# A change to a kernel

A Trainium2 kernel in raw Bass. Each change is traced through the code before it is run; then its result is given, and at the end why.

## The inputs

From the reference program:

~~~python
kernel_name = 'mk_metaformer_d1_conv_nchw384_r4_fc019b'
~~~

The reference program's inputs, by name, type and shape:

~~~text
x: float32 [1, 96, 48, 48]
L0_conv_w_qkv: float32 [288, 96]
L0_conv_b_qkv: float32 [288]
L0_conv_w_dw: float32 [288, 1, 3, 3]
L0_conv_b_dw: float32 [288]
L0_conv_w_proj: float32 [96, 96]
L0_conv_b_proj: float32 [96]
L0_conv_temperature: float32 [8, 1, 1]
L0_conv_a1: float32 [1]
L0_conv_a2: float32 [1]
L0_conv_a3: float32 [1]
L0_conv_a4: float32 [1]
L0_ffn_gate_w: float32 [96, 4]
L0_ffn_gate_b: float32 [4]
L0_ffn_w1: float32 [4, 96, 384]
L0_ffn_b1: float32 [4, 384]
L0_ffn_w2: float32 [4, 384, 96]
L0_ffn_b2: float32 [4, 96]
~~~

## The kernel

This version passes the check below. Parts that the changes do not touch are left out, as marked.

~~~python
import concourse.bass as bass
from concourse import mybir
from contextlib import ExitStack
F32 = mybir.dt.float32
F32R = mybir.dt.float32r
BF16 = mybir.dt.bfloat16
I32 = mybir.dt.int32
ALU = mybir.AluOpType
ACT = mybir.ActivationFunctionType
AX = mybir.AxisListType
C = 96
IMG = 48
TOK = IMG * IMG
POOL = IMG // 2
PIX = POOL * POOL
PAD = POOL + 2
HEADS = 8
DH = C // HEADS
KEEP = (DH // 2, DH * 2 // 3, DH * 3 // 4, DH * 4 // 5)
E = 4
HID = 4 * C
HT = HID // 128
NH = E * HT
CH = 384
NCH = TOK // CH
TPC = CH // 128
NT = TOK // 128
HALF = NCH // 2
NPAIR = NH // 2
LAG = 2
R_A, R_B, R_D = 1.19462228, 0.8408186804293909, 0.3181392240115599
R_UNIT = 8.297690914887248
R_SQ = 1.0 / R_UNIT ** 2
IDLE = {"start": 21, "softmax": 2}
BY_SCALAR = (1, 3, 5)
FIRST = 6
XT_PARTS = (0, 3, 9, 18)
XP = 5
XW = C + E
GO_PARTS = ((0, 0, 3), (2, 3, 9), (3, 9, 18))
BY_VECTOR_2 = (0, 1, 2, 3, 4, 5, 6, 7, 13, 14, 15, 16, 17)
BY_SCALAR_2 = (8, 9, 10, 11, 12)
SCALAR_TILES = {1: (8, 9), 2: (10, 11, 12)}
TURNS_IN_FIRST = ((), (), (), (1,), (2,), (3, 4))
WHOLE = {0: (0, 1, 2, 3, 4), 1: (), NCH - 1: (4, 5)}
EARLY_WHOLE = len(WHOLE[0]) + len(WHOLE[1])
TURN_ORDER = ((0, 0), (1, 0), (1, 1), (0, 1))
PREFILL = ((3,), (4,), (5, 6, 7, 8, 9, 10, 11, 12, 0, 1, 2, 13, 14, 15, 16, 17))
KEPT = 6
TURN_GATES_AT = 0
SECOND_CHUNK = {1: ((0, 0),), 2: ((0, 1),), 3: ((0, 2), (0, 3)), 4: ((1, 0),), 5: ((1, 1),)}
LAST_LOW_AT = 1
HB = 3
BANK = 512
TB = PIX // C
HP = PIX // 2
P_QKV = 0
P_PROJ = P_QKV + 3 * C
P_GATE = P_PROJ + C
P_DW = P_GATE + E
P_SPLIT = P_DW + 27
P_BDW = P_SPLIT
P_PW = P_BDW + 3
P_BPROJ = P_PW + C
P_TEMP = P_BPROJ + 1
P_A = P_TEMP + 1
P_B2 = P_A + 4
P_END = P_B2 + E
K_ID = 0
K_BLK = K_ID + 128
K_TRI = K_BLK + C
K_CEN = K_TRI + DH * DH
K_END = K_CEN + XW
PAIR_ORDER = ((1, 0), (0, 0), (2, 0), (1, 1), (0, 1), (1, 2), (0, 2), (2, 1), (2, 2))
QKV_ORDER = tuple((g, 2 * h + i) for g, h in PAIR_ORDER for i in range(2))
PAIR_BANK = {pair: (0, 2, 6)[i % 3] for i, pair in enumerate(PAIR_ORDER)}
TURNS_AHEAD = {(1, 0): (0, 1), (1, 2): (2, 3), (0, 3): (4,), (1, 4): (5,)}
K_POOLED = 1 + PAIR_ORDER.index((1, 2))
Q_POOLED = 1 + PAIR_ORDER.index((0, 2))
V_POOLED = len(PAIR_ORDER)
Q_TAPS = 3
KNORM_AT = 8
def finished(q):
    return tuple(e for e in range(E) if (HT * e + HT - 1) // 2 == q)
def gated_now(c, p):
    if is_chunk(c, 0):
        return ()
    if is_chunk(c, 1):
        return SECOND_CHUNK.get(p, ())
    if p < LAG:
        return tuple((c - 1, e) for e in finished(p - LAG + NPAIR))
    return tuple((c, e) for e in finished(p - LAG))
def is_kept(c, e):
    return isinstance(c, int) and c * E + e < KEPT
def is_whole(c, p):
    return isinstance(c, int) and p in WHOLE.get(c, ())
def pairs_until(c, p):
    return (divmod(n, NPAIR) for n in range(c * NPAIR + p + 1))
def splits(c, p):
    if isinstance(c, int):
        return sum(not is_whole(d, q) for d, q in pairs_until(c, p))
    return c * NPAIR + p + 1 - EARLY_WHOLE
def no_split_ahead(c, p):
    return isinstance(c, int) and splits(c, p) < 1
def is_chunk(c, n):
    return isinstance(c, int) and c == n
def build(nc, x, xt, par, b1, w1, w2, const, gbias, gates, out):
    ctx = ExitStack()
    with ctx:
        def sb(name, shape, dt=F32):
            return ctx.enter_context(nc.sbuf_tensor(name, shape, dt))
        def sem(name):
            return ctx.enter_context(nc.semaphore(name))
        psum = ctx.enter_context(nc.psum_tensor("psum", [128, 8 * BANK], F32))
        def bank(b, rows=C, cols=BANK, at=0):
            return psum[0:rows, b * BANK + at:b * BANK + at + cols]
        xs = sb("xs", [C, TOK])
        pars = sb("pars", [C + 1, P_END])
        cst = sb("cst", [128, K_END])
# ... lines 120 to 195 left out
        gop = sqj
        y0 = sb("y0", [C, KEPT * CH])
        yg = sb("yg", [C, E * CH])
        x_in = sem("x_in")
        xt_in = [sem(f"xt_in{i}") for i in range(3)]
# ... lines 201 to 231 left out
        l1_done, gelu_done, h_split, l2_done = sem("l1_done"), sem("gelu_done"), sem("h_split"), sem("l2_done")
        gates_out, gb_in = sem("gates_out"), [sem(f"gb_in{e}") for e in range(E)]
        gb0_in = [sem(f"gb0_in{i}") for i in range(2)]
        y_gated, acc_done = sem("y_gated"), sem("acc_done")
        y0_done = sem("y0_done")
        last_l2, last_gated, last_sum = sem("last_l2"), sem("last_gated"), sem("last_sum")
        gcompared = sem("gcompared")
        out_done = sem("out_done")
        block = ctx.enter_context(nc.Block())
        def padded(g):
            return pooled[:, g * PAD * PAD:(g + 1) * PAD * PAD].rearrange("p (a b) -> p a b", b=PAD)
        def tap(g, t, r0=0, rows=POOL):
            dy, dx = divmod(t, 3)
            return padded(g)[:, r0 + dy:r0 + dy + rows, dx:dx + POOL]
        def by_tile(t):
            return t[:, :].rearrange("p (t e) -> p t e", e=E)
        def per_expert(t):
            return t[:, :].unsqueeze(2).broadcast_to([128, NT, E])
        def grid(ap):
            return ap.rearrange("p (a b) -> p a b", b=POOL)
        def turn_bank(i, c):
            if i == 0:
                return 4 + c % 2
            return 5 - c % 2 if c else 2
        def x2_tile(k, n=C, at=0):
            b, t = (7, k) if k < TPC else (4 + (k - TPC) // XP, (k - TPC) % XP)
            return bank(b, 128, n, at=t * XW + at)
        def bank_tiles(b):
            return range(TPC) if b == 7 else range(TPC + (b - 4) * XP, TPC + (b - 3) * XP)
        def wait_normalised(engine, tiles):
            for order, which in ((BY_VECTOR_2, "by_vector"), (BY_SCALAR_2, "by_scalar")):
                last = max((order.index(k) + 1 for k in tiles if k in order), default=0)
                if last:
                    engine.wait_ge(ln[1][which], last)
        def tap_of(t, ap, b):
            dy, dx = divmod(t, 3)
            r = b * POOL // 2 + dy
            return ap[:, :].rearrange("p (a b) -> p a b", b=PAD)[:, r:r + POOL // 2, dx:dx + POOL]
        def x2_views(ap, c):
            px = CH // 4
            xv = cols(xs, c).rearrange("p (n f) -> p n f", f=4)
            return xv, cols(ap, c, px).unsqueeze(2).broadcast_to([C, px, 4])
        def xt_part(i):
            return slice(XT_PARTS[i] * C, XT_PARTS[i + 1] * C)
        def last_half(b):
            return slice(TOK - CH + b * CH // 2, TOK - CH + (b + 1) * CH // 2)
        def cols(ap, c, n=CH):
            return ap[:, bass.ds(c * n, n)]
        @block.sync
        def _(sp):
            for i in range(3):
                sp.dma_start(xT[:, xt_part(i)], xt[:, xt_part(i)]).then_inc(xt_in[i], 16)
            sp.wait_ge(xt_in[2], 16)
            sp.dma_start(w1s[0:C, :].rearrange("p (e h) -> p e h", e=E),
                         w1.rearrange("e d h -> d e h")).then_inc(w1_in, 16)
            sp.dma_start(w1s[C:C + 1, :], b1).then_inc(w1_in, 16)
            sp.dma_start(w2s[:, :].rearrange("p (j d) -> p j d", d=C),
                         w2.rearrange("e (t p) d -> p (e t) d", p=128)).then_inc(w2_in, 16)
            sp.dma_start(xs[:, :], x).then_inc(x_in, 16)
            sp.dma_start(gbs[:, :], gbias).then_inc(gbias_in, 16)
            sp.wait_ge(gT_copied, 1)
            sp.dma_start(gates.rearrange("e (t p) -> t e p", p=128), gateT[:, :]).then_inc(gates_out, 16)
            sp.wait_ge(gates_out, 16)
            for i in range(2):
                sp.dma_start(gb0[:, 2 * i * CH:2 * (i + 1) * CH].rearrange("p (e n) -> p e n", n=CH),
                             gates[2 * i:2 * i + 2, 0:CH].partition_broadcast(C)).then_inc(gb0_in[i], 16)
            for c in range(1, NCH + 1):
                if c < NCH:
                    for e in range(E):
                        if c > 1:
                            sp.wait_ge(y_gated, (c - 1) * E + e + 1)
                        sp.dma_start(cols(gb, e), gates[e, c * CH:(c + 1) * CH].partition_broadcast(C)).then_inc(gb_in[e], 16)
                if c < NCH:
                    sp.wait_ge(acc_done, c * E)
                    sp.dma_start(out[:, (c - 1) * CH:c * CH], cols(xs, c - 1)).then_inc(out_done, 16)
            for b in range(2):
                sp.wait_ge(last_sum, b + 1)
                sp.dma_start(out[:, last_half(b)], xs[:, last_half(b)]).then_inc(out_done, 16)
            sp.wait_ge(out_done, 16 * (NCH + 1))
        @block.gpsimd
        def _(pool):
            def low(dst, src, hi, done):
                return pool.tensor_tensor(dst, src, hi.bitcast(F32), ALU.subtract).then_inc(done, 1)
            pool.memset(pooled[:, :], 0.0).then_inc(ones_set, 1)
            pool.wait_ge(ones_set, 1)
            pool.memset(go[C:C + 1, :], 1.0).then_inc(go_set, 1)
            pool.wait_ge(go_set, 1)
            pool.wait_ge(par_in, 32)
            pool.wait_ge(dw_split, 1)
            low(dw_lo[:, :], pars[0:C, P_DW:P_DW + 27], dw_hi[:, :], dw_split)
            pool.wait_ge(dw_split, 2)
            pool.wait_ge(ident_in, 16)
            def low_diagonal(t):
                pool.tensor_scalar(diag_lo[:, t * C:(t + 1) * C], ident[0:C, 0:C],
                                   dw_lo[:, 9 + t:10 + t].bitcast(F32), None, ALU.mult).then_inc(diag_set, 1)
            for t in range(9):
                low_diagonal(t)
            for t in range(Q_TAPS, 9):
                pool.tensor_scalar(qd_lo[:, t * C:(t + 1) * C], ident[0:C, 0:C],
                                   dw_lo[:, t:t + 1].bitcast(F32), None, ALU.mult).then_inc(qd_set, 1)
            pool.wait_ge(ln[0]["by_vector"], NT - 3 * len(BY_SCALAR))
            pool.wait_ge(w_high, 1)
            low(w1_lo[:, :], w1s[:, :], w1_hi[:, :], w_split)
            pool.wait_ge(w_high, 2)
            low(w2_lo[:, :], w2s[:, :], w2_hi[:, :], w_split)
            pool.wait_ge(kp_split, 1)
            low(kp_lo[:, :], pooled[:, PAD * PAD:2 * PAD * PAD], kp_hi[:, :], kp_split)
            pool.wait_ge(qp_split, 1)
            low(qp_lo[:, :], pooled[:, 0:PAD * PAD], qp_hi[:, :], qp_split)
            pool.wait_ge(x_in, 16)
            pool.wait_ge(x2_prefilled, 1)
            pool.wait_ge(proj_ready, 2)
            pool.wait_ge(raw_taken, 2)
            for c in range(NCH):
                if c == HALF:
                    pool.wait_ge(gate_done, 1)
                xv, pv = x2_views(pr, c)
                pool.tensor_tensor(xv, xv, pv, ALU.add).then_inc(x2_ready, 1)
            pool.wait_ge(x2_ready, NCH)
            for c in range(NCH):
                for e in range(E if c < NCH - 1 else E - 1):
                    pool.wait_ge(y_gated, c * E + e + 1)
                    if e:
                        pool.wait_ge(acc_done, c * E + e)
                    pool.tensor_tensor(cols(xs, c), cols(xs, c), cols(yg, e), ALU.add).then_inc(acc_done, 1)
        @block.scalar
        def _(act):
            act.dma_start(pars[0:C, :], par[0:C, :]).then_inc(par_in, 16)
            act.dma_start(pars[C:C + 1, :], par[C:C + 1, :]).then_inc(par_in, 16)
            act.dma_start(cst[:, 0:K_BLK], const[:, 0:K_BLK]).then_inc(ident_in, 16)
            act.dma_start(cst[:, K_BLK:], const[:, K_BLK:]).then_inc(cst_in, 16)
            act.wait_ge(par_in, 32)
            act.activation(dw_hi[:, :], pars[0:C, P_DW:P_DW + 27], ACT.Copy).then_inc(dw_split, 1)
            act.wait_ge(go_set, 1)
            act.activation(xn_lo[C:C + 1, :], go[C:C + 1, :], ACT.Copy, scale=0.0).then_inc(lastrow_set, 1)
            act.wait_ge(ident_in, 16)
            for t in range(9):
                w = P_DW + 9 + t
                act.activation(diag_hi[:, t * C:(t + 1) * C], ident[0:C, 0:C], ACT.Copy,
                               scale=pars[0:C, w:w + 1]).then_inc(diag_set, 1)
            def normalise(c):
                act.wait_ge(ln[0]["rstd"], 1 if c * TPC < FIRST else 2)
                for k in range(c * TPC, (c + 1) * TPC):
                    act.activation(xnT[:, k * C:(k + 1) * C], xT[:, k * C:(k + 1) * C], ACT.Identity,
                                   scale=seed[:, k:k + 1], bias=nmr[:, k:k + 1]).then_inc(ln[0]["by_scalar"], 1)
            def normalise_x2(k):
                act.activation(xnT[:, k * C:(k + 1) * C], x2_tile(k), ACT.Copy,
                               scale=seed[:, k:k + 1]).then_inc(ln[1]["by_scalar"], 1)
            def copy_turned(c):
                act.wait_ge(ln[0]["turned"], c + 1)
                act.activation(cols(go, c)[0:C], bank(turn_bank(0, c), cols=CH), ACT.Copy).then_inc(xn_copied, 1)
            def take_high(c):
                act.wait_ge(ln[1]["turned"], c + 1)
                act.activation(cols(xn_hi, c)[0:C], bank(turn_bank(1, c), cols=CH), ACT.Copy).then_inc(ln[1]["hi"], 1)
# ... lines 386 to 419 left out
            for b in range(2):
                act.activation(khat[:, b * HP:(b + 1) * HP], qkc[:, PIX + b * HP:PIX + (b + 1) * HP], ACT.Copy,
                               scale=rnorm[:, 1:2]).then_inc(khat_ready, 1)
            for i, (g, b) in enumerate(TURN_ORDER):
                    act.wait_ge(qkT_done, i + 1)
                    act.activation(qkT[:, g * PIX + b * HP:g * PIX + (b + 1) * HP],
                                   bank(2 + 4 * g + b, cols=HP), ACT.Copy).then_inc(qkT_copied, 1)
            act.wait_ge(nmax_done, 1)
            act.activation(ex[:, :], sc[:, :], ACT.Exp, bias=nmax[:, 0:1]).then_inc(exp_done, 1)
            for n, (b, t0, t1) in enumerate(GO_PARTS):
                act.wait_ge(av_done, n + 1)
                px = (t1 - t0) * 32
# ... lines 432 to 437 left out
            def projection(b):
                act.wait_ge(proj_done, b + 1)
                act.activation(pr[:, b * HP:(b + 1) * HP], bank(1 + 2 * b, cols=HP), ACT.Identity,
                               bias=pars[0:C, P_BPROJ:P_BPROJ + 1]).then_inc(proj_ready, 1)
# ... lines 442 to 444 left out
            def gelu(c, p):
# ... lines 446 to 448 left out
                if is_whole(c, p):
                    if not (is_chunk(c, 0) and p < HB):
                        act.wait_ge(l2_done, 2 * (c * NPAIR + p - HB + 1))
                    act.activation(cols(h_whole, p % HB, 2 * CH).rearrange("p (j n) -> p j n", n=CH), src,
                                   ACT.Gelu).then_inc(gelu_done, 1)
                    return
                if not no_split_ahead(c, p - 2):
                    act.wait_ge(h_split, splits(c, p - 2))
                act.wait_ge(l2_done, 2 * (c * NPAIR + p - HB + 1))
# ... lines 458 to 460 left out
            def take_gates():
                act.wait_ge(gT_done, 1)
                act.activation(gateT[:, :], bank(4, NT * E, 128), ACT.Copy).then_inc(gT_copied, 1)
            def keep_outputs(c, q):
                for e in finished(q):
                    if c * E + e < KEPT:
                        act.wait_ge(l2_done, c * NH + (e + 1) * HT)
                        act.activation(cols(y0, c * E + e), bank(7 - e % 2, cols=CH), ACT.Identity,
                                       bias=pars[0:C, P_B2 + e:P_B2 + e + 1]).then_inc(y0_done, 1)
            def chunk(c):
                for p in range(NPAIR):
                    if is_chunk(c, 1) and p == TURN_GATES_AT:
                        take_gates()
                    gelu(c, p)
                    if is_chunk(c, 0):
                        if p == 1:
                            act.wait_ge(raw_taken, 2)
                        for k in SCALAR_TILES.get(p, ()):
                            normalise_x2(k)
                        for d in TURNS_IN_FIRST[p]:
                            take_high(d)
                        if p == 3:
                            act.wait_ge(gsub_done, 1)
                            act.activation(ge[:, :], gs[:, :], ACT.Tanh, scale=0.5).then_inc(gexp_done, 1)
                    if (is_chunk(c, 0) or is_chunk(c, 1)) and p >= LAG:
                        keep_outputs(c, p - LAG)
                    if is_chunk(c, 1):
                        if p == TURN_GATES_AT + 1:
                            take_high(5)
                        if p < LAG:
                            keep_outputs(0, p - LAG + NPAIR)
            chunk(0)
            chunk(1)
            with act.Fori(2, NCH - 1) as c:
                chunk(c)
            chunk(NCH - 1)
        @block.vector
        def _(dve):
            chain = [0]
            def link(ins, beside=None, step=0):
                chain[0] += 1
                ins.then_inc(dve_chain, 1)
                if beside:
                    beside(step)
                dve.wait_ge(dve_chain, chain[0])
            def rsqrt(y, v, nh, t, u, beside=None, out=None, factor=None):
                dve.tensor_scalar(nh, v, -0.5, None, ALU.mult)
                link(dve.tensor_scalar(y.bitcast(I32), v.bitcast(I32), -0.5, 1595932665.0, ALU.mult, ALU.add),
                     beside, 1)
                link(dve.tensor_tensor(t, y, y, ALU.mult), beside, 2)
                link(dve.tensor_tensor(t, t, nh, ALU.mult), beside, 3)
                dve.scalar_tensor_tensor(y, t, R_A, y, ALU.add, ALU.mult)
                link(dve.scalar_tensor_tensor(u, t, R_A, t, ALU.add, ALU.mult), beside, 4)
                if factor is not None:
                    dve.tensor_tensor(out, y, factor, ALU.mult)
                link(dve.scalar_tensor_tensor(t, t, R_A, u, ALU.add, ALU.mult), beside, 5)
                link(dve.scalar_tensor_tensor(u, t, R_B, t, ALU.add, ALU.mult), beside, 6)
                y = y if out is None else out
                return dve.scalar_tensor_tensor(y, u, R_D, y, ALU.add, ALU.mult)
            def low_from_bank(c):
                dve.wait_ge(ln[1]["hi"], c + 1)
                dve.tensor_tensor(cols(xn_lo, c)[0:C], bank(turn_bank(1, c), cols=CH),
                                  cols(xn_hi, c)[0:C].bitcast(F32), ALU.subtract).then_inc(ln[1]["lo"], 1)
            def split(c, p):
                n = c * NPAIR + p
                dve.wait_ge(gelu_done, n + 1)
                dve.wait_ge(l2_done, 2 * (n - HB + 1))
                h = cols(hf, p % 2, 2 * CH)
                hi, lo = cols(h_hi, p % HB, 2 * CH), cols(h_lo, p % HB, 2 * CH)
                dve.tensor_tensor(lo, h, hi.bitcast(F32), ALU.subtract).then_inc(h_split, 1)
            def second_norm():
                moments = mv[:, :].rearrange("p (t k) -> p t k", k=2)
                done = ln[1]["stats"]
                def statistics(k):
                    dve.wait_ge(x2T_done, k + 1 if k == TPC - 1 else (k + XP - TPC) // XP * XP + TPC)
                    dve.bn_stats(stats[:, k * 6:(k + 1) * 6], x2_tile(k)).then_inc(done, 1)
                def normalise(k):
                    dve.tensor_scalar(xnT[:, k * C:(k + 1) * C], x2_tile(k), seed[:, k:k + 1], None,
                                      ALU.mult).then_inc(ln[1]["by_vector"], 1)
                def scale(z, beside):
                    for k in range(z.start, z.stop):
                        dve.wait_ge(done, k + 1)
                        ins = dve.bn_aggr(mv[:, 2 * k:2 * k + 2], stats[:, k * 6:(k + 1) * 6])
                    link(ins, beside, 0)
                    link(dve.tensor_scalar(var[:, z], moments[:, z, 1], 1e-5, R_SQ, ALU.add, ALU.mult))
                    return rsqrt(seed[:, z], var[:, z], nhalf[:, z], newton[:, z], newton2[:, z], beside)
                def beside_first(step):
                    if step >= 2:
                        statistics(TPC + step - 2)
# ... lines 550 to 571 left out
            def first_norm():
                moments = mv[:, :].rearrange("p (t k) -> p t k", k=2)
                done = ln[0]["stats"]
                def statistics(k):
                    if k in XT_PARTS:
                        dve.wait_ge(xt_in[XT_PARTS.index(k)], 16)
                    dve.bn_stats(stats[:, k * 6:(k + 1) * 6], xT[:, k * C:(k + 1) * C]).then_inc(done, 1)
                def normalise(k):
                    dve.tensor_scalar(xnT[:, k * C:(k + 1) * C], xT[:, k * C:(k + 1) * C], mv[:, 2 * k:2 * k + 1],
                                      seed[:, k:k + 1], ALU.subtract, ALU.mult).then_inc(ln[0]["by_vector"], 1)
                def scale(z, beside):
                    for k in range(z.start, z.stop):
                        dve.wait_ge(done, k + 1)
                        ins = dve.bn_aggr(mv[:, 2 * k:2 * k + 2], stats[:, k * 6:(k + 1) * 6])
                    link(ins, beside, 0)
                    link(dve.tensor_scalar(var[:, z], moments[:, z, 1], 1e-6, R_SQ, ALU.add, ALU.mult))
                    link(rsqrt(seed[:, z], var[:, z], nhalf[:, z], newton[:, z], newton2[:, z], beside))
                    dve.scalar_tensor_tensor(nmr[:, z], moments[:, z, 0], -1.0, seed[:, z], ALU.mult,
                                             ALU.mult).then_inc(ln[0]["rstd"], 1)
                def beside_first(step):
                    statistics(FIRST + step)
# ... lines 593 to 600 left out
                for c in (2, 4):
                    for k in range(c * TPC, (c + 1) * TPC):
                        normalise(k)
                    if c == 2:
                        pool(1, 0)
            def pool(g, h):
                dve.wait_ge(qkv_done, 1 + QKV_ORDER.index((g, 2 * h + 1)))
                b = PAIR_BANK[g, h]
                src = psum[0:C, b * BANK:(b + 2) * BANK].rearrange("p (c n) -> p c n", n=BANK)[:, :, 0:CH].rearrange(
                    "p c (a b f) -> p c a b f", b=POOL, f=4)
                dst = padded(g)[:, 1 + 8 * h:9 + 8 * h, 1:1 + POOL].rearrange("p (c a) b -> p c a b", c=2)
                dve.tensor_reduce(dst, src, AX.X, ALU.max).then_inc(pool_done, 1)
            dve.memset(idle_b[:, :].bitcast(F32), 0.0).then_inc(idle_set, 1)
            dve.memset(xn_hi[C:C + 1, :].bitcast(F32), 1.0).then_inc(lastrow_set, 1)
            dve.wait_ge(ones_set, 1)
            first_norm()
            for g, h in PAIR_ORDER[1:]:
                pool(g, h)
            dve.wait_ge(pool_done, V_POOLED)
            def whole_tap(g, t, first, o, done):
                w = pars[0:C, P_DW + 9 * g + t:P_DW + 9 * g + t + 1]
                if first:
                    return dve.tensor_scalar(grid(o), tap(g, t), w, pars[0:C, P_BDW + g:P_BDW + g + 1], ALU.mult,
                                             ALU.add)
                dve.wait_ge(done, t)
                return dve.scalar_tensor_tensor(grid(o), tap(g, t), w, grid(o), ALU.mult, ALU.add)
            def v_tap(t):
                whole_tap(2, t, t == 0, vc[:, :], vtap_done).then_inc(vtap_done if t < 8 else v_ready, 1)
            for t in range(KNORM_AT):
                if t < Q_TAPS:
                    whole_tap(0, t, t == 0, qpart[:, :], qtap_done).then_inc(qtap_done, 1)
                v_tap(t)
            def v_beside(step):
                if KNORM_AT + step < 9:
                    v_tap(KNORM_AT + step)
            dve.wait_ge(ssq_done, 2)
            link(dve.tensor_scalar(n2[:, 1:2], ssq[:, 1:2], ssq[:, 3:4], 1e-24 * R_SQ, ALU.add, ALU.max), v_beside, 0)
            rsqrt(rnorm[:, 1:2], n2[:, 1:2], n2h[:, 1:2], n2t[:, 1:2], n2u[:, 1:2], v_beside).then_inc(knorm_done, 1)
            dve.wait_ge(qtap_done, Q_TAPS)
            for b in range(2):
                dve.wait_ge(qmm_done, b + 1)
                q = qkc[:, b * HP:(b + 1) * HP]
                dve.tensor_tensor(q, bank(b, cols=HP), qpart[:, b * HP:(b + 1) * HP],
                                  ALU.add).then_inc(qconv_done, 1)
                dve.wait_ge(qconv_done, b + 1)
                ins = dve.scalar_tensor_tensor(sqj[:, b * HP:(b + 1) * HP], q, R_SQ, q, ALU.mult, ALU.mult,
                                               accum_out=ssq[:, 2 * b:2 * b + 1])
            link(ins)
            link(dve.tensor_scalar(n2[:, 0:1], ssq[:, 0:1], ssq[:, 2:3], 1e-24 * R_SQ, ALU.add, ALU.max))
            link(rsqrt(rnorm[:, 0:1], n2[:, 0:1], n2h[:, 0:1], n2t[:, 0:1], n2u[:, 0:1], out=rqt[:, :],
                       factor=pars[0:C, P_TEMP:P_TEMP + 1]))
            dve.wait_ge(score_done, 1)
            link(dve.scalar_tensor_tensor(sc_blk[:, :], bank(1, cols=C), rqt[:, 0:1], cst[0:C, K_BLK:K_BLK + C],
                                          ALU.mult, ALU.mult))
            link(dve.tensor_reduce(sc[:, :], sc_blk[:, :].rearrange("p (h d) -> p d h", d=DH), AX.X, ALU.add))
            dve.tensor_reduce(nmax[:, :], sc[:, :], AX.X, ALU.max, negate=True).then_inc(nmax_done, 1)
            other = sc[:, :].unsqueeze(1).broadcast_to([C, DH, DH])
            own = sc[:, :].unsqueeze(2).broadcast_to([C, DH, DH])
            sq3 = lambda t: t[:, :].rearrange("p (i j) -> p i j", j=DH)
            link(dve.tensor_tensor(sq3(ahead), other, own, ALU.subtract))
            link(dve.tensor_tensor(above[:, :], ahead[:, :], cst[0:C, K_TRI:K_TRI + DH * DH], ALU.is_gt))
            link(dve.tensor_reduce(rank[:, :], sq3(above), AX.X, ALU.add))
            dve.wait_ge(exp_done, 1)
            for i, k in enumerate(KEEP):
                ins = dve.scalar_tensor_tensor(kept[:, i * DH:(i + 1) * DH], rank[:, :], float(k), ex[:, :],
                                               ALU.is_lt, ALU.mult, accum_out=ksum[:, i:i + 1])
# ... lines 667 to 670 left out
            link(dve.tensor_tensor(by_k(scaled), by_k(kept), coef[:, :].unsqueeze(2).broadcast_to([C, 4, DH]),
                                   ALU.mult))
            link(dve.tensor_reduce(att[:, :], scaled[:, :].rearrange("p (k d) -> p d k", d=DH), AX.X, ALU.add))
            dve.tensor_tensor(att_blk[:, :].rearrange("p (h d) -> p h d", d=DH),
                              att[:, :].unsqueeze(1).broadcast_to([C, HEADS, DH]),
# ... lines 676 to 679 left out
            def scores_less_maximum():
                dve.wait_ge(gbias_in, 16)
                dve.wait_ge(raw_taken, 2)
                link(dve.tensor_tensor(by_tile(gs), by_tile(gs), gbs[:, :].unsqueeze(1).broadcast_to([128, NT, E]),
                                       ALU.add))
                link(dve.tensor_reduce(gm[:, :], by_tile(gs), AX.X, ALU.max))
                dve.tensor_tensor(by_tile(gs), by_tile(gs), per_expert(gm), ALU.subtract).then_inc(gsub_done, 1)
            def compare_experts():
                dve.wait_ge(gsub_done, 1)
                g4 = gcmp[:, :].rearrange("p (t i j) -> p t i j", i=E, j=E)
                other = by_tile(gs).unsqueeze(2).broadcast_to([128, NT, E, E])
                own = by_tile(gs).unsqueeze(3).broadcast_to([128, NT, E, E])
                link(dve.tensor_tensor(g4, other, own, ALU.is_gt))
                for i in range(1, E):
                    dve.tensor_tensor(g4[:, :, i, 0:i], other[:, :, i, 0:i], own[:, :, i, 0:i],
                                      ALU.is_ge).then_inc(gcompared, 1)
                dve.wait_ge(gcompared, E - 1)
                dve.tensor_reduce(grank[:, :], g4, AX.X, ALU.add).then_inc(gcompared, 1)
            def weigh_experts():
                dve.wait_ge(gcompared, E)
                dve.wait_ge(gexp_done, 1)
                dve.tensor_scalar(gs[:, :], ge[:, :], -1.0, 1.0, ALU.mult, ALU.add)
                link(dve.tensor_scalar(ge[:, :], ge[:, :], 1.0, None, ALU.add))
                link(dve.reciprocal(gs[:, :], gs[:, :]))
                link(dve.tensor_tensor(ge[:, :], ge[:, :], gs[:, :], ALU.mult))
                dve.tensor_reduce(gm[:, :], by_tile(ge), AX.X, ALU.add)
                link(dve.scalar_tensor_tensor(gate[:, :], grank[:, :], 2.0, ge[:, :], ALU.is_lt, ALU.mult))
                link(dve.tensor_reduce(gsum[:, :], by_tile(gate), AX.X, ALU.add))
                link(dve.scalar_tensor_tensor(gm[:, :], gm[:, :], 1e-9, gsum[:, :], ALU.mult, ALU.add))
                link(dve.reciprocal(gsum[:, :], gm[:, :]))
                dve.tensor_tensor(by_tile(gate), by_tile(gate), per_expert(gsum), ALU.mult).then_inc(gate_done, 1)
            def output(c, e):
                if is_chunk(c, 0):
                    dve.wait_ge(gb0_in[e // 2], 16)
                else:
                    dve.wait_ge(gb_in[e], 16 * c)
                if not is_chunk(c, 0):
                    dve.wait_ge(acc_done, (c - 1) * E + e + 1)
                if is_kept(c, e):
                    dve.wait_ge(y0_done, c * E + e + 1)
                    dve.tensor_tensor(cols(yg, e), cols(y0, c * E + e), cols(gb0 if c == 0 else gb, e),
                                      ALU.mult).then_inc(y_gated, 1)
                else:
                    dve.wait_ge(l2_done, c * NH + (e + 1) * HT)
                    dve.scalar_tensor_tensor(cols(yg, e), bank(7 - e % 2, cols=CH),
                                             pars[0:C, P_B2 + e:P_B2 + e + 1], cols(gb, e),
                                             ALU.add, ALU.mult).then_inc(y_gated, 1)
            def chunk(c):
                for p in range(NPAIR):
                    if not is_whole(c, p):
                        split(c, p)
                    if is_chunk(c, 1) and p == LAST_LOW_AT:
                        low_from_bank(5)
                    for d, e in gated_now(c, p):
                        output(d, e)
            second_norm()
            scores_less_maximum()
            low_from_bank(1)
            compare_experts()
            low_from_bank(2)
            weigh_experts()
            low_from_bank(3)
            low_from_bank(4)
            split(0, NPAIR - 1)
            chunk(1)
            with dve.Fori(2, NCH - 1) as c:
                chunk(c)
            chunk(NCH - 1)
            output(NCH - 1, E - 2)
            dve.wait_ge(gb_in[E - 1], 16 * (NCH - 1))
            dve.wait_ge(acc_done, (NCH - 1) * E)
            for b in range(2):
                y = cols(yg, E - 1)[:, b * CH // 2:(b + 1) * CH // 2]
                dve.wait_ge(last_l2, b + 1)
                dve.scalar_tensor_tensor(y, bank(6 - 2 * b, cols=CH // 2), pars[0:C, P_B2 + E - 1:P_B2 + E],
                                         cols(gb, E - 1)[:, b * CH // 2:(b + 1) * CH // 2],
                                         ALU.add, ALU.mult).then_inc(last_gated, 1)
                if b == 0:
                    dve.wait_ge(acc_done, NCH * E - 1)
                dve.wait_ge(last_gated, b + 1)
                dve.tensor_tensor(xs[:, last_half(b)], xs[:, last_half(b)], y, ALU.add).then_inc(last_sum, 1)
        @block.tensor
        def _(pe):
            def idle(n, b):
                for _ in range(n):
                    pe.matmul(bank(b, 128), idle_b[:, 0:128], idle_b[:, :], start=True, stop=True)
            def turn_back(i, c):
                if i == 0:
                    if c >= 2:
                        pe.wait_ge(xn_copied, c - 1)
                else:
                    wait_normalised(pe, range(c * TPC, (c + 1) * TPC))
                    if c in (1, 2):
                        wait_normalised(pe, bank_tiles(turn_bank(1, c)))
                    elif c >= 3:
                        pe.wait_ge(ln[1]["lo"], c - 1)
                    if c == NCH - 1:
                        pe.wait_ge(gT_copied, 1)
                which = "by_scalar" if c in BY_SCALAR else "by_vector"
                ahead = sum((d in BY_SCALAR) == (c in BY_SCALAR) for d in range(c)) * TPC
                for t in range(TPC):
                    k = c * TPC + t
                    if i == 0:
                        pe.wait_ge(ln[0][which], ahead + t + 1)
                    ins = pe.transpose(bank(turn_bank(i, c), cols=128, at=t * 128), xnT[:, k * C:(k + 1) * C], ident)
                ins.then_inc(ln[i]["turned"], 1)
            def three(o, w_hi, w_lo, m_hi, m_lo, start=True, stop=True):
                pe.matmul(o, w_hi, m_hi, start=start, stop=False)
                pe.matmul(o, w_lo, m_hi, start=False, stop=False)
                return pe.matmul(o, w_hi, m_lo, start=False, stop=stop)
# ... lines 790 to 796 left out
            pe.wait_ge(go_set, 1)
            for i, (g, c) in enumerate(QKV_ORDER):
                for d in TURNS_AHEAD.get((g, c), ()):
                    turn_back(0, d)
                pe.wait_ge(xn_copied, c + 1)
# ... lines 802 to 805 left out
                elif i == 5:
                    pe.wait_ge(wx_set, 2)
                if i % 2 == 0 and i >= 6:
                    pe.wait_ge(pool_done, i // 2 - 2)
                w = slice(P_QKV + g * C, P_QKV + (g + 1) * C)
                pe.matmul(bank(PAIR_BANK[g, c // 2] + c % 2, cols=CH), pars[:, w], cols(go, c),
                          start=True, stop=True).then_inc(qkv_done, 1)
            def conv(at, taps, w_hi, w_lo, p_hi, p_lo, split, done):
                for b in range(2):
                    for t in taps:
                        d = slice(t * C, (t + 1) * C)
                        pe.matmul(bank(at + b, cols=HP), w_hi[:, d], tap_of(t, p_hi, b), start=(t == taps[0]),
                                  stop=False)
                        pe.matmul(bank(at + b, cols=HP), w_lo[:, d], tap_of(t, p_hi, b), start=False, stop=False)
                    pe.wait_ge(split, 2)
                    for t in taps:
                        ins = pe.matmul(bank(at + b, cols=HP), w_hi[:, t * C:(t + 1) * C], tap_of(t, p_lo, b),
                                        start=False, stop=(t == 8))
                    ins.then_inc(done, 1)
            pe.wait_ge(xn_copied, NCH)
            pe.wait_ge(diag_set, 18)
            pe.wait_ge(kp_split, 1)
# ... lines 828 to 832 left out
            def turn(g, b):
                for t in range(TB // 2):
                    at = b * HP + t * C
                    src = khat[:, at:at + C] if g else qkc[:, at:at + C]
                    ins = pe.transpose(bank(2 + 4 * g + b, cols=C, at=t * C), src, ident[0:C, 0:C])
                ins.then_inc(qkT_done, 1)
            def prefill(tiles):
                for k in tiles:
                    ins = pe.matmul(x2_tile(k, XW), xs[:, k * 128:(k + 1) * 128], cst[0:C, K_CEN:K_END],
                                    start=k in (0, TPC, TPC + XP, TPC + 2 * XP), stop=False, skip_group_check=True)
                return ins
# ... lines 844 to 846 left out
            def scores(b):
                for j in range(b * TB // 2, (b + 1) * TB // 2):
                    ins = pe.matmul(bank(1, cols=C), qkT[:, j * C:(j + 1) * C],
                                    qkT[:, PIX + j * C:PIX + (j + 1) * C], start=(j == 0), stop=(j == TB - 1))
                return ins
            for g, b in TURN_ORDER[:3]:
                pe.wait_ge(khat_ready if g else qconv_done, b + 1)
                turn(g, b)
            prefill(PREFILL[0])
# ... lines 856 to 871 left out
            pe.wait_ge(go_set, 1)
            for n, (b, t0, t1) in enumerate(GO_PARTS):
                pe.wait_ge(gelu_o, n + 1)
                for k in range(t0, t1):
                    pe.matmul(x2_tile(k, XW), go[:, k * 128:(k + 1) * 128], wx[:, :], start=False, stop=True,
                              skip_group_check=True).then_inc(x2T_done, 1)
            def projection(b):
                pe.matmul(bank(1 + 2 * b, cols=HP), pars[0:C, P_PROJ:P_PROJ + C], gop[:, b * HP:(b + 1) * HP],
                          start=True, stop=True).then_inc(proj_done, 1)
# ... lines 881 to 884 left out
            def turn_gates():
                pe.wait_ge(gate_done, 1)
                pe.wait_ge(ln[1]["lo"], 4)
                pe.transpose(bank(4, NT * E, 128), gate[:, :], ident).then_inc(gT_done, 1)
# ... lines 889 to 891 left out
            def opening_products():
                for high in (True, False):
                    if not high:
                        pe.wait_ge(ln[1]["lo"], 1)
                    for j in range(2):
                        w = slice(j * 128, (j + 1) * 128)
                        o = bank(j, 128, CH)
                        if high:
                            if j == 1:
                                pe.wait_ge(proj_ready, 1)
                            pe.matmul(o, w1_hi[:, w], cols(xn_hi, 0), start=True, stop=False)
                            pe.matmul(o, w1_lo[:, w], cols(xn_hi, 0), start=False, stop=False)
                        else:
                            ins = pe.matmul(o, w1_hi[:, w], cols(xn_lo, 0), start=False, stop=True)
                ins.then_inc(l1_done, 1)
            def first_product(c, p):
                for j in (2 * p, 2 * p + 1):
                    if is_chunk(c, 1) and j == 2 * TURN_GATES_AT + 1:
                        turn_gates()
                    w = slice(j * 128, (j + 1) * 128)
                    ins = three(bank(2 * (p % 2) + j % 2, 128, CH), w1_hi[:, w], w1_lo[:, w], cols(xn_hi, c),
                                cols(xn_lo, c))
                ins.then_inc(l1_done, 1)
            def output_bank_free(c, e):
                if is_chunk(c, 0) and e < 2:
                    wait_normalised(pe, bank_tiles(7 - e))
                    pe.wait_ge(raw_taken, 1)
                    return
                if is_kept(c, e - 2):
                    pe.wait_ge(y0_done, c * E + e - 1)
                else:
                    pe.wait_ge(y_gated, c * E + e - 1)
            def second_product(c, q):
                if is_whole(c, q):
                    pe.wait_ge(gelu_done, c * NPAIR + q + 1)
                else:
                    pe.wait_ge(h_split, splits(c, q))
                for j in (2 * q, 2 * q + 1):
                    e, t = divmod(j, HT)
                    if t == 0:
                        output_bank_free(c, e)
                    o = bank(7 - e % 2, cols=CH)
                    w = slice(j * C, (j + 1) * C)
                    at = (q % HB) * 2 * CH + (j % 2) * CH
                    if is_whole(c, q):
                        ins = pe.matmul(o, w2s[:, w], h_whole[:, at:at + CH], start=(t == 0), stop=(t == HT - 1))
                    else:
                        ins = three(o, w2_hi[:, w], w2_lo[:, w], h_hi[:, at:at + CH], h_lo[:, at:at + CH],
                                    start=(t == 0), stop=(t == HT - 1))
                    ins.then_inc(l2_done, 1)
            def chunk(c):
                for p in range(NPAIR):
                    if not (is_chunk(c, 0) and p < 2):
                        pe.wait_ge(gelu_done, c * NPAIR + p - 1)
                    if p == 0 and isinstance(c, int) and c:
                        pe.wait_ge(ln[1]["hi"], c + 1)
                        pe.wait_ge(ln[1]["lo"], c + 1)
                    if is_chunk(c, 0) and p == 1:
                        pe.wait_ge(proj_ready, 2)
                    if is_chunk(c, 0) and p == 0:
                        opening_products()
                    else:
                        first_product(c, p)
                    if is_chunk(c, 0):
                        for d in TURNS_IN_FIRST[p]:
                            turn_back(1, d)
                    if is_chunk(c, 1) and p == TURN_GATES_AT + 1:
                        turn_back(1, 5)
                    if p >= LAG:
                        second_product(c, p - LAG)
                    elif not is_chunk(c, 0):
                        second_product(c - 1, p - LAG + NPAIR)
            chunk(0)
            chunk(1)
            pe.wait_ge(ln[1]["lo"], NCH)
            with pe.Fori(2, NCH - 1) as c:
                chunk(c)
            chunk(NCH - 1)
            def last_product(j, b, at):
                return pe.matmul(bank(6 - 2 * b, cols=CH // 2), w2s[:, j * C:(j + 1) * C],
                                 h_whole[:, at + b * CH // 2:at + (b + 1) * CH // 2],
                                 start=(j == NH - HT), stop=(j == NH - 1))
            q = NPAIR - LAG
            at = (q % HB) * 2 * CH
            pe.wait_ge(gelu_done, NCH * NPAIR - 1)
            j = 2 * q
            pe.matmul(bank(7, cols=CH), w2s[:, j * C:(j + 1) * C], h_whole[:, at:at + CH],
                      start=False, stop=True).then_inc(l2_done, 1)
            output_bank_free(NCH - 1, E - 1)
            for b in range(2):
                last_product(j + 1, b, at + CH)
            at = ((q + 1) % HB) * 2 * CH
            pe.wait_ge(gelu_done, NCH * NPAIR)
            for b in range(2):
                last_product(j + 2, b, at)
                last_product(j + 3, b, at + CH).then_inc(last_l2, 1)
def _constants():
    import numpy as np
    k = np.zeros((128, K_END), np.float32)
    k[:, K_ID:K_ID + 128] = np.eye(128)
    k[:C, K_BLK:K_BLK + C] = np.kron(np.eye(HEADS), np.ones((DH, DH)))
    k[:C, K_CEN:K_CEN + C] = np.eye(C) - 1.0 / C
    k[:, K_TRI:K_TRI + DH * DH] = -np.finfo(np.float32).tiny * np.tril(np.ones((DH, DH)), -1).reshape(-1)
    return k
def kernel(x, L0_conv_w_qkv, L0_conv_b_qkv, L0_conv_w_dw, L0_conv_b_dw, L0_conv_w_proj, L0_conv_b_proj,
           L0_conv_temperature, L0_conv_a1, L0_conv_a2, L0_conv_a3, L0_conv_a4,
           L0_ffn_gate_w, L0_ffn_gate_b, L0_ffn_w1, L0_ffn_b1, L0_ffn_w2, L0_ffn_b2):
    import numpy as np
    import concourse.bacc as bacc
    from concourse import mybir as mb
    from concourse.bass_utils import run_bass_kernel_spmd as run
    f = lambda a: np.ascontiguousarray(np.asarray(a))
    xp = f(f(x).reshape(C, POOL, 2, POOL, 2).transpose(0, 1, 3, 2, 4)).reshape(C, TOK)
# ... lines 1005 to 1013 left out
    par[:C, P_TEMP] = np.repeat(f(L0_conv_temperature).reshape(-1), DH)
    for i, a in enumerate((L0_conv_a1, L0_conv_a2, L0_conv_a3, L0_conv_a4)):
        par[:C, P_A + i] = f(a)[0]
    par[:C, P_B2:P_B2 + E] = f(L0_ffn_b2).T
    arrays = {
# ... lines 1019 to 1025 left out
        "gbias": np.tile(f(L0_ffn_gate_b).reshape(1, E), (128, 1)),
    }
    nc = bacc.Bacc("TRN2", target_bir_lowering=False, num_devices=1)
    args = [nc.dram_tensor(n, a.shape, mb.dt.float32, kind="ExternalInput").ap() for n, a in arrays.items()]
    gates = nc.dram_tensor("gates", (E, TOK), mb.dt.float32, kind="Internal").ap()
    out = nc.dram_tensor("out", (C, TOK), mb.dt.float32, kind="ExternalOutput").ap()
# ... lines 1032 to 1036 left out
~~~

## The check

Each version is built for the chip and then run in the instruction-level simulator with its race detector on. The run must end, and the outputs must be finite and agree with the reference within bounds. A version can fail by a data race, a semaphore race, a deadlock, NaN or inf, wrong values, a read of memory that it has not written, or a refusal by the build. The simulator fills memory that was never written with NaN and refuses most reads of bytes that still belong to an earlier tile.

## Change 1, to the kernel above

~~~diff
--- before.py
+++ after.py
@@ -46,9 +46,13 @@
 EARLY_WHOLE = len(WHOLE[0]) + len(WHOLE[1])
 TURN_ORDER = ((0, 0), (1, 0), (1, 1), (0, 1))
 PREFILL = ((3,), (4,), (5, 6, 7, 8, 9, 10, 11, 12, 0, 1, 2, 13, 14, 15, 16, 17))
-KEPT = 6
+KEPT = E
 TURN_GATES_AT = 0
-SECOND_CHUNK = {1: ((0, 0),), 2: ((0, 1),), 3: ((0, 2), (0, 3)), 4: ((1, 0),), 5: ((1, 1),)}
+GATED_EARLY = {(1, 2): ((0, 3),), (1, 3): ((1, 0),), (1, 4): ((1, 1),), (1, 5): ((0, 2),),
+               (2, 0): ((1, 2),), (2, 1): ((1, 3),), (2, 2): ((0, 0),), (2, 3): ((2, 0),), (2, 4): ((2, 1),),
+               (2, 5): ((0, 1),)}
+FIRST_GATED = tuple(o for at in sorted(GATED_EARLY) for o in GATED_EARLY[at]) + ((2, 2), (2, 3))
+SENT_AT = {3: (1,), 4: (0, 2), 5: (3,), 6: (4,)}
 LAST_LOW_AT = 1
 HB = 3
 BANK = 512
@@ -83,13 +87,19 @@
 def finished(q):
     return tuple(e for e in range(E) if (HT * e + HT - 1) // 2 == q)
 def gated_now(c, p):
-    if is_chunk(c, 0):
-        return ()
-    if is_chunk(c, 1):
-        return SECOND_CHUNK.get(p, ())
+    if isinstance(c, int) and c < 3:
+        return GATED_EARLY.get((c, p), ())
     if p < LAG:
         return tuple((c - 1, e) for e in finished(p - LAG + NPAIR))
     return tuple((c, e) for e in finished(p - LAG))
+def gated_until(c, e):
+    if isinstance(c, int) and c < 3:
+        return FIRST_GATED.index((c, e)) + 1
+    return c * E + e + 1
+def slot_before(c, e):
+    if isinstance(c, int) and c < 3:
+        return max((n + 1 for n, o in enumerate(FIRST_GATED[:FIRST_GATED.index((c, e))]) if o[1] == e), default=0)
+    return (c - 1) * E + e + 1
 def is_kept(c, e):
     return isinstance(c, int) and c * E + e < KEPT
 def is_whole(c, p):
@@ -299,11 +309,11 @@
                 if c < NCH:
                     for e in range(E):
                         if c > 1:
-                            sp.wait_ge(y_gated, (c - 1) * E + e + 1)
+                            sp.wait_ge(y_gated, gated_until(c - 1, e))
                         sp.dma_start(cols(gb, e), gates[e, c * CH:(c + 1) * CH].partition_broadcast(C)).then_inc(gb_in[e], 16)
-                if c < NCH:
-                    sp.wait_ge(acc_done, c * E)
-                    sp.dma_start(out[:, (c - 1) * CH:c * CH], cols(xs, c - 1)).then_inc(out_done, 16)
+                for d in SENT_AT.get(c, ()):
+                    sp.wait_ge(acc_done, max(gated_until(d, e) for e in range(E)))
+                    sp.dma_start(out[:, d * CH:(d + 1) * CH], cols(xs, d)).then_inc(out_done, 16)
             for b in range(2):
                 sp.wait_ge(last_sum, b + 1)
                 sp.dma_start(out[:, last_half(b)], xs[:, last_half(b)]).then_inc(out_done, 16)
@@ -348,12 +358,12 @@
                 xv, pv = x2_views(pr, c)
                 pool.tensor_tensor(xv, xv, pv, ALU.add).then_inc(x2_ready, 1)
             pool.wait_ge(x2_ready, NCH)
-            for c in range(NCH):
-                for e in range(E if c < NCH - 1 else E - 1):
-                    pool.wait_ge(y_gated, c * E + e + 1)
-                    if e:
-                        pool.wait_ge(acc_done, c * E + e)
-                    pool.tensor_tensor(cols(xs, c), cols(xs, c), cols(yg, e), ALU.add).then_inc(acc_done, 1)
+            order = FIRST_GATED + tuple((c, e) for c in range(3, NCH) for e in range(E))
+            for n, (c, e) in enumerate(order[:-1]):
+                pool.wait_ge(y_gated, n + 1)
+                if n:
+                    pool.wait_ge(acc_done, n)
+                pool.tensor_tensor(cols(xs, c), cols(xs, c), cols(yg, e), ALU.add).then_inc(acc_done, 1)
         @block.scalar
         def _(act):
             act.dma_start(pars[0:C, :], par[0:C, :]).then_inc(par_in, 16)
@@ -713,8 +723,8 @@
                     dve.wait_ge(gb0_in[e // 2], 16)
                 else:
                     dve.wait_ge(gb_in[e], 16 * c)
-                if not is_chunk(c, 0):
-                    dve.wait_ge(acc_done, (c - 1) * E + e + 1)
+                if not isinstance(c, int) or slot_before(c, e):
+                    dve.wait_ge(acc_done, slot_before(c, e))
                 if is_kept(c, e):
                     dve.wait_ge(y0_done, c * E + e + 1)
                     dve.tensor_tensor(cols(yg, e), cols(y0, c * E + e), cols(gb0 if c == 0 else gb, e),
@@ -742,7 +752,8 @@
             low_from_bank(4)
             split(0, NPAIR - 1)
             chunk(1)
-            with dve.Fori(2, NCH - 1) as c:
+            chunk(2)
+            with dve.Fori(3, NCH - 1) as c:
                 chunk(c)
             chunk(NCH - 1)
             output(NCH - 1, E - 2)
@@ -917,10 +928,11 @@
                     wait_normalised(pe, bank_tiles(7 - e))
                     pe.wait_ge(raw_taken, 1)
                     return
-                if is_kept(c, e - 2):
-                    pe.wait_ge(y0_done, c * E + e - 1)
+                d, f = (c, e - 2) if e >= 2 else (c - 1, e + 2)
+                if is_kept(d, f):
+                    pe.wait_ge(y0_done, d * E + f + 1)
                 else:
-                    pe.wait_ge(y_gated, c * E + e - 1)
+                    pe.wait_ge(y_gated, gated_until(d, f))
             def second_product(c, q):
                 if is_whole(c, q):
                     pe.wait_ge(gelu_done, c * NPAIR + q + 1)
@@ -964,7 +976,8 @@
             chunk(0)
             chunk(1)
             pe.wait_ge(ln[1]["lo"], NCH)
-            with pe.Fori(2, NCH - 1) as c:
+            chunk(2)
+            with pe.Fori(3, NCH - 1) as c:
                 chunk(c)
             chunk(NCH - 1)
             def last_product(j, b, at):
~~~

### Trace

1. Hunks in order.
   - Constants: `KEPT` 6→4; `SECOND_CHUNK` becomes `GATED_EARLY`, `FIRST_GATED`, `SENT_AT`.
   - `gated_now` reads the table for integer c below 3; `gated_until` and `slot_before` are new count functions on `y_gated` and `acc_done`.
   - sync: waits for `gb` reloads and the order of output stores.
   - gpsimd: order of the adds into `xs`.
   - vector: `acc_done` wait in `output`; chunk 2 unrolled, `Fori(3, NCH - 1)`.
   - tensor: `output_bank_free` for banks 6 and 7; chunk 2 unrolled.

2. Numbers. NCH = 6, E = 4, HT = 3, NPAIR = 6. `finished` gives e0 at q=1, e1 at 2, e2 at 4, e3 at 5. Sorted keys make `FIRST_GATED`, positions 1 to 12: (0,3) (1,0) (1,1) (0,2) (1,2) (1,3) (0,0) (2,0) (2,1) (0,1) (2,2) (2,3).

3. Does the vector queue increment `y_gated` in that order? Chunk 1 emits positions 1–4 at p=2..5, chunk 2 emits 5–10 at p=0..5. Chunk 3 runs with a register c: p=0 gives (2,2), p=1 gives (2,3), then (3,0) at p=3 and (3,1) at p=4. From 13 on the order is c-major, so position = c*E+e+1. Gpsimd uses the same list, 23 entries without (5,3). The final `acc_done` waits of 20 and 23 can both be met.

4. `KEPT` = 4 leaves chunk 0 in `y0`, sized [C, 4*CH]. Scalar `keep_outputs(0, q)` writes e0, e1 in chunk 0 and e2, e3 in chunk 1 at p=0,1. `keep_outputs(1, q)` tests 4+e < 4 and emits nothing. `output(0,3)` waits `y0_done` ≥ 4, produced before gelu(1,2), whose `gelu_done` 9 the preceding `split(1,2)` already needs. No cycle. The last read of `y0` is (0,1) at chunk 2 p=5, and nothing printed rewrites `y0`. The allocation of `gb0` is in left-out lines; its printed writers are only the two `gb0_in` DMAs, so its longer life cannot be faulted on the printed lines.

5. Slot reuse in `yg`, where a writer must wait for the add of the slot's former tenant.
   - e0: (1,0) has none; (0,0) waits 2; (2,0) waits 7; (3,0) uses the formula 9, at or past 8.
   - e1: (1,1) none; (2,1) waits 3; (0,1) waits 9; (3,1) waits 10, which is exactly (0,1).
   - e2: (0,2) none; (1,2) waits 4; (2,2) in register form waits 7, at or past 5.
   - e3: (0,3) none; (1,3) waits 1; (2,3) waits 8, at or past 6.
   Each number is below the writer's own position, so gpsimd can reach it from earlier gatings. The add chain `pool.wait_ge(acc_done, n)` makes the count name definite adds.

6. Are banks 6 and 7 read before they are overwritten? (1,0) now reads bank 7 straight: `l2_done` ≥ 15, which comes from j=2 in `second_product(1, 1)` at tensor p=3; the vector engine is at p=3 too.
   - (1,0) into bank 7 waits `y0_done` 3, (1,1) into bank 6 waits 4.
   - (1,2) at tensor chunk 1 p=5 waits `y_gated` 2, (1,3) at chunk 2 p=0 waits 3.
   - (2,0) waits 5, (2,1) waits 6, (2,2) waits 8.
   - (2,3) is issued in chunk 3 with register c: the formula gives 2*4+1+1 = 10, while (2,1) is position 9. Stronger than needed; is 10 reachable? It is (0,1), at vector chunk 2 p=5 after `split(2,5)`. That needs gelu(2,5) and `l2_done` 30, both from tensor work in chunk 2 up to p=5, and `acc_done` 9. All precede the wait.
   - (3,0) waits 11 and (3,1) waits 12, matching (2,2), (2,3).
   Tail: `output_bank_free(5, 3)` waits 22 = (5,1). The Trainium skill (PSUM page) makes same bank and quadrant the collision unit; while the vector engine reads one of 6/7 the tensor engine may be on the other, and re-entry needs the counts above.

7. A middle trip for deadlock: vector chunk 2 p=0. `split(2,0)` needs `gelu_done` 13 and `l2_done` 20; then (1,2) needs `l2_done` 21 from j=8 of `second_product(1, 4)` at tensor chunk 2 p=0, which needs `h_split` of (1,4), long done. Next, (1,3) at p=1 needs 24, from `second_product(1, 5)` at tensor p=1. (2,0) at p=3 needs 27 from j=2 of q=1, at tensor p=3; (2,1) at p=4 needs 30 from q=2. The bank waits inside those trips (3, 5, 6) are earlier gatings.

8. Sync queue. c=2 reloads wait `y_gated` 2, 3, 5, 6, the readers (1,0)…(1,3). c=3 waits 8, 9, 11, 12. Can the in-order queue block on 11 while something needs a later load? (2,2) needs `gb_in[2]` ≥ 32, loaded at c=2, and (3,0) needs `gb_in[0]` 48, issued before the wait for 11. It frees. c=4 waits 13–16, c=5 waits 17–20. No two loads on one `gb_in[e]` overlap, since the reader waited for the first before incrementing `y_gated`.

9. Stores: chunk 1 after `acc_done` 6, where (1,3) is 6th; chunk 0 after 10, with (0,1) 10th; chunk 2 after 12; chunk 3 after 16; chunk 4 after 20 at c=6. Five stores plus two halves are 7 = NCH+1, as the last `out_done` wait asks. At c=6 the reload branch is skipped.

10. Unrolling chunk 2 on the tensor engine adds `ln[1]["hi"]` and `["lo"]` ≥ 3, already covered for `lo` by the wait for NCH; `hi` must precede `lo`. Integer `splits(2,0)` = 13-5 = 8 equals the register formula, so scalar, which keeps `Fori(2, NCH - 1)`, agrees. Both other loops run c=3,4, followed by chunk 5. Correctness of `xs`: each chunk still gets four adds, chunk 0's in another fp32 order only.

11. Left-out lines (first_norm, gelu, kernel, second_norm in part) are not touched by the diff. No fault found. The riskiest access is the early, direct read of bank 7 for (1,0) and its reuse by (1,2); `pe.wait_ge(y_gated, gated_until(d, f))` with value 2 closes it. The forecast is that the version passes, with residual doubt over the unseen placement of `gb0`.

Verdict before the run: it passes the check (chance of passing: 91 in 100).

### Result

The version passed the check. It also gave the right result on a Trainium2 chip.

## Why change 1 passed

A near version failed with a data race:

~~~text
RaceCondition: Single-core race (core 0)
WRITE(yg) without proper synchronization with prior op READ(yg) which is Pool instruction #43, but this WRITE is only synchronized with Pool instructions through #41.
Prior Instruction I-192 :  PL TensorTensor wait:S[acc_done]>=9 out=[dt.float32@xs_set:[[2304, 96], [1, 384]]] in=[dt.float32@xs_set:[[2304, 96], [1, 384]], dt.float32@yg_set+1152:[[1536, 96], [1, 384]]] op=AluOpType.add  update:S[acc_done]++1
[cut]
~~~

From that version to this one:

~~~diff
--- before.py
+++ after.py
@@ -49,7 +49,7 @@
 KEPT = E
 TURN_GATES_AT = 0
-GATED_EARLY = {(1, 2): ((0, 0),), (1, 3): ((1, 0),), (1, 4): ((1, 1),), (1, 5): ((0, 1),),
-               (2, 0): ((1, 2),), (2, 1): ((1, 3),), (2, 2): ((0, 2),), (2, 3): ((2, 0),), (2, 4): ((2, 1),),
-               (2, 5): ((0, 3),)}
+GATED_EARLY = {(1, 2): ((0, 3),), (1, 3): ((1, 0),), (1, 4): ((1, 1),), (1, 5): ((0, 2),),
+               (2, 0): ((1, 2),), (2, 1): ((1, 3),), (2, 2): ((0, 0),), (2, 3): ((2, 0),), (2, 4): ((2, 1),),
+               (2, 5): ((0, 1),)}
 FIRST_GATED = tuple(o for at in sorted(GATED_EARLY) for o in GATED_EARLY[at]) + ((2, 2), (2, 3))
 SENT_AT = {3: (1,), 4: (0, 2), 5: (3,), 6: (4,)}
@@ -313,5 +313,5 @@
                         sp.dma_start(cols(gb, e), gates[e, c * CH:(c + 1) * CH].partition_broadcast(C)).then_inc(gb_in[e], 16)
                 for d in SENT_AT.get(c, ()):
-                    sp.wait_ge(acc_done, gated_until(d, E - 1))
+                    sp.wait_ge(acc_done, max(gated_until(d, e) for e in range(E)))
                     sp.dma_start(out[:, d * CH:(d + 1) * CH], cols(xs, d)).then_inc(out_done, 16)
             for b in range(2):
~~~

The change could most easily break at slot reuse in `yg`. `output(2, 2)` and `output(2, 3)` are issued in chunk 3 with a register `c`, so `slot_before` skips `FIRST_GATED` and returns `(c - 1) * E + e + 1`: 7 and 8. That number is enough only if the slot's former tenant was added by then.

In this version's `GATED_EARLY`, slot 3 held (1,3), position 6, and slot 2 held (1,2), position 5. Next, (3,0) waits 9 against (2,0) at 8, and (3,1) waits 10 against (0,1) at exactly 10. The chain `pool.wait_ge(acc_done, n)` makes each count stand for definite adds.

The near table put `((0, 3),)` at (2, 5), position 10. The message's Pool read waits `S[acc_done]>=9`, so it is position 10, and `yg_set+1152` is 3 * 384, slot 3: the add of (0,3). The write was covered only through #41, two Pool instructions earlier, which is position 8. The writer is not printed; it is likely (2,3), the slot-3 gating whose wait is 8.

The rule, that a slot's writer must wait for its reader's add, follows from the code and the message. The chip run of this version also gave the right result; the near version on a chip is not run.

The trace in hindsight. The forecast was right. Step 5 decided it: it compared the register-form waits with each slot's last tenant, including "(2,3) waits 8, at or past 6", the comparison that fails in the near order (8 against 10). The last step instead ranked the early read of bank 7 as riskiest; its counts also hold.

Step 4 left the placement of `gb0` open because its allocation is in left-out lines; the passing run shows no conflict there in the simulator, and the chip result was right as well. Step 9's `max(...)` changes the count for chunk 0 with this table: (0,3) is position 1, while chunk 0 is complete only at 10.

To carry over. When a hand-written order feeds a loop that keeps a closed-form semaphore count, compare that count with the table position of the slot's last reader for each output the register form covers first.
